# A change to a kernel

A Trainium2 kernel in raw Bass. Each change is traced through the code before it is run; then its result is given, and at the end why.

## The inputs

From the reference program:

~~~python
kernel_name = 'mk_xattn_ffn_d1_seqx_r4_d5b3d6'
~~~

The reference program's inputs, by name, type and shape:

~~~text
x: float32 [4, 512, 256]
ctx_1024: float32 [4, 512, 256]
L0_xattn_wq: float32 [256, 256]
L0_xattn_wk: float32 [256, 256]
L0_xattn_wv: float32 [256, 256]
L0_xattn_wo: float32 [256, 256]
L0_ffn_w1: float32 [4, 256, 1024]
L0_ffn_b1: float32 [4, 1024]
L0_ffn_w2: float32 [4, 1024, 256]
L0_ffn_b2: float32 [4, 256]
L0_ffn_wr: float32 [256, 4]
L0_ffn_br: float32 [4]
~~~

## The kernel

This version passes the check below. Parts that the changes do not touch are left out, as marked.

~~~python
import concourse.bass as bass
from concourse import mybir
from contextlib import ExitStack
F32 = mybir.dt.float32
F32R = mybir.dt.float32r
I32 = mybir.dt.int32
U32 = mybir.dt.uint32
ACT = mybir.ActivationFunctionType
ALU = mybir.AluOpType
X = mybir.AxisListType.X
P = 128
B, L, D = 4, 512, 256
NI = L // P
DC = D // P
# ... lines 15 to 17 left out
H, E = 1024, 4
HC = H // P
EPS = 1e-5
N = B * L
TS = 256
NS = TS // P
NT = (2 * N + E * (TS - 1)) // TS
# ... lines 25 to 27 left out
ROW = D + 1 + E
NOBODY = 2 * N
COLS = {}
# ... lines 31 to 34 left out
    COLS[_name] = (_at, _at + _n)
    _at += _n
NCONST = _at
def xattn_ffn_kernel(nc, x, ctx_in, wq, wk, wv, wo, w1, b1, w2, b2, wr, br, consts, out):
    with ExitStack() as stack:
        at = [16512]
        def place(name, shape, dt=F32):
            n = 4
            for s in shape[1:]:
                n *= s
            t = nc.alloc_sbuf_tensor_at(name, shape, dt, offset=at[0])
            at[0] += (n + 31) // 32 * 32
            return t
        def sem(name):
            return stack.enter_context(nc.semaphore(name))
        rows = nc.dram_tensor("rows_by_expert", (ROWS, ROW), F32)
        out_rows = out.rearrange("b t d -> (b t) d")
        ct = place("constants", [P, NCONST])
        def const(name, rows_=P):
            a, z = COLS[name]
            return ct[0:rows_, a:z]
        w1raw = place("w1raw", [P, E, DC, H])
        w2hi = place("w2hi", [P, E, HC, D], F32R)
        w2lo = place("w2lo", [P, E, HC, D], F32R)
        b1t = place("b1t", [P, E, HC])
        table = place("tile_table", [1, 2, NT], I32)
        fillrow = place("fill_row", [1, E], I32)
        sofar = place("chosen_so_far", [P, B * NI + 1, E])
        gam = place("gelu_b1", [P, E * HC])
        gamhi = place("gelu_b1_hi", [P, E * HC], F32R)
        gamlo = place("gelu_b1_lo", [P, E * HC], F32R)
# ... lines 66 to 72 left out
        prods = place("products", [P, 2, 4, D])
        fx = place("folded_x", [P, NI, D])
        fc = place("folded_ctx", [P, NI, D])
        fct = place("folding_ctx", [P, 2, D])
        cs = place("ctx_ring", [P, 2, NI, D])
        cross = place("cross_spectrum", [P, 2, 2, D])
        cwo = place("ctx_wo", [P, DC, 2, D])
        vwo = place("value_wo", [P, DC, 2, D])
        mixt = place("mix_t", [P, DC, P])
        evens = place("even_part", [P, DC, TS])
        corr = place("corr", [P, DC, L])
        xt2 = nc.alloc_sbuf_tensor_at("xhat_t", [P, DC, L], F32, offset=at[0] - DC * L * 4)
        wv_s = place("wv_s", [P, DC, D])
        wo_s = place("wo_s", [P, DC, D])
        wr_s = place("wr_s", [P, DC, E])
        br_s = place("br_s", [P, E])
        b1rows = place("b1rows", [E * HC, P])
        w2stage = place("w2_stage", [P, 2, D])
        stats = place("stats", [P, NI, 6])
        mv = place("mean_var", [P, NI, 2])
        rstd = place("rstd", [P, NI, 1])
        vare = place("var_eps", [P, NI, 1])
        nmr = place("neg_mean_rstd", [P, NI, 1])
        stats2 = place("stats2", [P, NI, 6])
        mv2 = place("mean_var2", [P, NI, 2])
        rstd2 = place("rstd2", [P, NI, 1])
        vare2 = place("var_eps2", [P, NI, 1])
        nmr2 = place("neg_mean_rstd2", [P, NI, 1])
# ... lines 101 to 134 left out
        at[0] = phases
        w1hi = place("w1hi", [P, 2, DC, H], F32R)
        w1lo = place("w1lo", [P, 2, DC, H], F32R)
        start_hs = at[0]
        hs = place("hidden", [P, HC, TS])
        kb = place("row_shift", [P, E, D])
        xhi = place("xhat_hi", [P, 2, DC, TS], F32R)
        xlo = place("xhat_lo", [P, 2, DC, TS], F32R)
# ... lines 143 to 148 stand in the diff
        hlo = place("hidden_lo", [P, 2, HC, TS], F32R)
        yk = place("y_shifted", [P, NS, D])
        yg = place("y_gated", [P, 2, NS, D])
        end_b = at[0]
        at[0] = start_hs
        b2b = place("b2_all", [P, E, D])
        ck = place("gelu_b1_w2", [P, E, D])
        assert at[0] <= start_hhi
# ... lines 157 to 167 stand in the diff
        s_dfull, s_dfree = sem("bank01_full"), sem("bank01_free")
        s_b1x, s_b1t = sem("b1_transposed"), sem("b1_copied")
        s_mv, s_rstd, s_xn, s_fx, s_fc = [sem(n) for n in ("x_stats", "x_rstd", "x_normed", "x_folded", "ctx_folded")]
        s_kq, s_kev, s_prod, s_cross = [sem(n) for n in ("kq_spectra", "k_copied", "kq_products", "cross_ready")]
        s_inv, s_even, s_corr, s_ntop, s_exp6, s_mix = [sem(n) for n in
            ("inverse_ready", "even_copied", "corr_ready", "neg_max_ready", "exp6_ready", "mix_ready")]
        s_cwo, s_cwoc, s_vwo, s_vwoc, s_mt, s_mtc, s_att, s_x1 = [sem(n) for n in
            ("ctx_wo_ready", "ctx_wo_copied", "value_wo_ready", "value_wo_copied", "mix_transposed", "mix_t_copied",
             "att_ready", "x1_ready")]
        s_mv2, s_rstd2, s_xhat, s_log, s_gap, s_exg = [sem(n) for n in
            ("x1_stats", "x1_rstd", "xhat_ready", "logits_ready", "gap_ready", "exp_gap_ready")]
        s_chosen, s_pre, s_rank, s_route, s_table = [sem(n) for n in
            ("chosen_ready", "prefix_ready", "prefix_read", "route_ready", "table_ready")]
        s_scat = [sem(f"scattered{i}") for i in range(2)]
        s_blank, s_fill, s_x1out = sem("blank_ready"), sem("padding_written"), sem("x1_written")
        s_dve, s_pool = sem("vector_step"), sem("gpsimd_step")
        s_gam, s_gamhi, s_gamlo, s_ck, s_kb = [sem(n) for n in
            ("gelu_b1_ready", "gelu_b1_hi_ready", "gelu_b1_lo_ready", "c_ready", "row_shift_ready")]
        s_xg = [sem(f"tile_in{i}") for i in range(2)]
        s_tr, s_xhi, s_xlo, s_w1hi, s_w1lo = [sem(n) for n in
# ... lines 188 to 199 stand in the diff
        KF = HC // 2
        def in_pairs(eng, tile, first, last):
            pairs = (last + 1 - first) // 2
# ... lines 203 to 210 left out
        def _(sp):
            def load_x(b):
                if b >= 2:
                    sp.wait_ge(s_fx, b - 1)
                sp.dma_start(xn[:, b % 2, :, :], x[b].rearrange("(i p) d -> p i d", p=P)).then_inc(s_xin[b % 2], 16)
            def load_residual(b):
                if b >= 2:
                    sp.wait_ge(s_x1out, 16 * (b - 1))
                    sp.wait_ge(s_xhat, b - 1)
                sp.dma_start(xs[:, b % 2, :, :], x[b].rearrange("(p i) d -> p i d", p=P)).then_inc(s_xres[b % 2], 16)
            def load_ctx(b):
                if b >= 2:
                    sp.wait_ge(s_fc, b - 1)
                    sp.wait_ge(s_cwo, 2 * (b - 1))
                sp.dma_start(cs[:, b % 2, :, :], ctx_in[b].rearrange("(i p) d -> p i d", p=P)).then_inc(s_cin[b % 2], 16)
            def load_w2(k):
                if k:
                    sp.wait_ge(s_w2, k)
# ... lines 229 to 241 stand in the diff
            sp.dma_start(wr_s[:, :, :], wr.rearrange("(c p) n -> p c n", p=P)).then_inc(s_wr, 16)
            sp.dma_start(br_s[:, :], br.partition_broadcast(P)).then_inc(s_wr, 16)
            load_residual(0)
            load_residual(1)
            for k in range(4):
                load_w2(k)
            sp.wait_ge(s_blank, 2)
            for k in range(SPARE):
                a = E * REGION + k * TS
                sp.dma_start(rows[a:a + TS, :].rearrange("(s p) c -> p s c", p=P), blank[:, :, :].broadcast_to((P, NS, ROW))).then_inc(s_fill, 16)
            for b in range(B):
                if b + 2 < B:
                    load_x(b + 2)
                    load_ctx(b + 2)
                sp.wait_ge(s_x1, b + 1)
                sp.dma_start(out[b].rearrange("(p i) d -> p i d", p=P), xs[:, b % 2, :, :]).then_inc(s_x1out, 16)
                if b + 2 < B:
                    load_residual(b + 2)
                if b < 3:
                    for k in range(4 * b + 4, 4 * b + 8):
                        load_w2(k)
            sp.wait_ge(s_x1, B)
            sp.dma_start(b2b[:, :, :], b2.partition_broadcast(P)).then_inc(s_b2, 16)
            sp.wait_ge(s_table, 1)
            for e in range(E):
                r = sp.value_load(fillrow[0:1, e:e + 1], min_val=e * REGION, max_val=e * REGION + N)
                sp.dma_start(rows[bass.ds(r, TS), :].rearrange("(s p) c -> p s c", p=P), blank[:, :, :].broadcast_to((P, NS, ROW))).then_inc(s_fill, 16)
            sp.wait_ge(s_fill, 16 * (SPARE + E))
            for r in range(2):
                sp.wait_ge(s_scat[r], 16 * 2 * NI * (B // 2))
            def load_tile(t, r, turn, first=False):
# ... lines 273 to 279 stand in the diff
            in_pairs(sp, load_tile, 2, NT - 1)
        @block.gpsimd
        def _(pool):
            n = [0]
            def step(ins):
                ins.then_inc(s_pool, 1)
                n[0] += 1
# ... lines 287 to 298 stand in the diff
                    pool.wait_ge(read, b)
                step(nc.gpsimd.tensor_scalar(v[:, :, :], src[:, :, 1:2], EPS, None, ALU.add))
                step(nc.gpsimd.tensor_tensor(r[:, :, :], v[:, :, :], mhalf[:, :, :], ALU.pow))
                step(nc.gpsimd.tensor_tensor(v[:, :, :], src[:, :, 0:1], r[:, :, :], ALU.mult))
                nc.gpsimd.tensor_scalar(m[:, :, :], v[:, :, :], -1.0, None, ALU.mult).then_inc(done, 1)
            def fold_ctx(b):
                pool.wait_ge(s_cin[b % 2], 16 * (b // 2 + 1))
                if b:
                    pool.wait_ge(s_dfull, use_of["front", b - 1, 1] + 1)
                c = cs[:, b % 2, :, :]
                step(nc.gpsimd.tensor_tensor(fct[:, :, :], c[:, 0:2, :], c[:, 2:4, :], ALU.add))
                nc.gpsimd.tensor_tensor(fc[:, 2:4, :], c[:, 0:2, :], c[:, 2:4, :], ALU.subtract)
                nc.gpsimd.tensor_tensor(fc[:, 0, :], fct[:, 0, :], fct[:, 1, :], ALU.add)
                step(nc.gpsimd.tensor_tensor(fc[:, 1, :], fct[:, 0, :], fct[:, 1, :], ALU.subtract))
                nc.gpsimd.memset(mhalf[:, :, :], -0.5).then_inc(s_fc, 1)
            def cross_spectrum(b):
                for eo in range(2):
                    pool.wait_ge(s_prod, 2 * b + eo + 1)
                    if b:
                        pool.wait_ge(s_inv, 2 * b)
                    pr = prods[:, eo, :, :]
                    if eo == 0:
                        step(nc.gpsimd.tensor_scalar(cross[:, 0, 0, :], pr[:, 1, :], const("NOTDC"), None, ALU.mult))
                        nc.gpsimd.tensor_tensor(cross[:, 0, 0, :], cross[:, 0, 0, :], pr[:, 0, :], ALU.add)
                        step(nc.gpsimd.tensor_tensor(cross[:, 0, 1, :], pr[:, 3, :], pr[:, 2, :], ALU.subtract))
                        nc.gpsimd.tensor_copy(cross[0:1, 0, 1, :], prods[0:1, 0, 1, :]).then_inc(s_cross, 1)
                    else:
                        nc.gpsimd.tensor_tensor(cross[:, 1, 0, :], pr[:, 0, :], pr[:, 1, :], ALU.add)
                        nc.gpsimd.tensor_tensor(cross[:, 1, 1, :], pr[:, 3, :], pr[:, 2, :], ALU.subtract).then_inc(s_cross, 1)
            def scatter(b):
                r = b % 2
                pool.wait_ge(s_route, b + 1)
                pool.wait_ge(s_xhat, b + 1)
                for k in range(2):
                    for i in range(NI):
                        pool.indirect_dma_start(
                            out=rows[:, :], out_offset=bass.IndirectOffsetOnAxis(ap=pos[:, b, k, i:i + 1], axis=0),
                            in_=pay[:, r, i, :], in_offset=None, bounds_check=ROWS - 1,
# ... lines 337 to 365 stand in the diff
                pool.wait_ge(s_w1hi, 2 * t + 2)
                if not first:
                    pool.wait_ge(s_h, HC * (t - 1))
                for c in range(DC):
                    nc.gpsimd.tensor_tensor(w1lo[:, r, c, :], w1raw[:, bass.ds(e, 1), c, :].rearrange("p a h -> p (a h)"),
                                            w1hi[:, r, c, :].bitcast(F32), ALU.subtract).then_inc(s_w1lo, 1)
            def add_rows(t, r, first=False):
                pool.wait_ge(s_meta, 2 * t + 2)
                if not first:
                    pool.wait_ge(s_hold, t)
# ... lines 376 to 381 left out
                nc.gpsimd.tensor_tensor(hold[:, 1:2], hold[:, 0:1], hold[:, 0:1], ALU.add).then_inc(s_hold, 1)
# ... lines 383 to 387 left out
            def tile(t, r, turn, edge=None):
                if edge != "last":
                    split_w1(t + 1, 1 - r, edge == "first")
                if edge != "first":
                    add_rows(t - 1, 1 - r, edge == "second")
# ... lines 393 to 399 stand in the diff
            tile(0, 0, 0, "first")
            tile(1, 1, 0, "second")
            in_pairs(pool, tile, 2, NT - 2)
            tile(NT - 1, (NT - 1) % 2, (NT - 1) // 2, "last")
# ... lines 404 to 406 left out
        def _(act):
            nc_act = nc.scalar.activation
# ... lines 409 to 413 left out
            def norm_x(b):
                normed(b, xn[:, b % 2, :, :], xn[:, b % 2, :, :], rstd, nmr, s_rstd, s_xn)
# ... lines 416 to 438 stand in the diff
                                  accum_out=sum6[:, 0, c, :])
                last.then_inc(s_exp6, 1)
            def values(b):
                for c in range(DC):
                    act.wait_ge(s_cwo, 2 * b + c + 1)
                    if b:
                        act.wait_ge(s_vwo, 2 * b)
                    nc_act(cwo[:, c, :, :], ps[:, INV + c, :], ACT.Copy).then_inc(s_cwoc, 1)
                for c in range(DC):
                    act.wait_ge(s_vwo, 2 * b + c + 1)
# ... lines 449 to 454 stand in the diff
                if b >= 2:
                    act.wait_ge(s_scat[b % 2], 16 * 2 * NI * (b // 2))
                normed(b, xs[:, b % 2, :, :], pay[:, b % 2, :, :], rstd2, nmr2, s_rstd2, s_xhat)
                for k in range(2):
                    from_bank(use_of["xhat", b, k], xt2[:, k, :])
            def exp_gap(b):
# ... lines 461 to 485 stand in the diff
                    act.wait_ge(s_h, HC * (t - 1))
                    act.wait_ge(s_w1lo, 2 * t - 2)
                for c in range(DC):
                    nc_act(w1hi[:, r, c, :], w1raw[:, bass.ds(e, 1), c, :].rearrange("p a h -> p (a h)"),
                           ACT.Copy).then_inc(s_w1hi, 1)
                nc_act(b1c[:, r, :], b1t[:, bass.ds(e, 1), :].rearrange("p a h -> p (a h)"), ACT.Copy).then_inc(s_b1c, 1)
            def split_x(t, r, first=False):
                act.wait_ge(s_tr, t + 1)
                if not first:
                    act.wait_ge(s_h, HC * (t - 1))
                nc_act(xhi[:, r, :, :], ps[:, XT, :], ACT.Copy).then_inc(s_xhi, 1)
            def gelus(t, r, first=False):
                act.wait_ge(s_b1c, t + 1)
                for h in range(HC):
                    act.wait_ge(s_h, HC * t + 2 * (h // 2) + 2)
                    if not first:
                        act.wait_ge(s_hlo, KF * (t - 1) + h // 2 + 1)
                    nc_act(hs[:, h, :], ps[:, HB + h // 2, (h % 2) * TS:(h % 2 + 1) * TS], ACT.Gelu,
                           bias=b1c[:, r, h:h + 1]).then_inc(s_gelu, 1)
# ... lines 505 to 509 left out
            act.wait_ge(s_x1, B)
# ... lines 511 to 515 left out
            tile(0, 0, 0, "first")
            in_pairs(act, tile, 1, NT - 2)
            tile(NT - 1, (NT - 1) % 2, (NT - 1) // 2, "last")
        @block.vector
        def _(dve):
            v = nc.vector
            n = [0]
            def step(ins):
                ins.then_inc(s_dve, 1)
                n[0] += 1
                dve.wait_ge(s_dve, n[0])
# ... lines 527 to 535 left out
            def stats_x(b):
                dve.wait_ge(s_xin[b % 2], 16 * (b // 2 + 1))
                moments(b, xn[:, b % 2, :, :], stats, mv, s_rstd, s_mv)
            def fold_x(b):
                dve.wait_ge(s_xn, b + 1)
                if b:
                    dve.wait_ge(s_dfull, use_of["front", b - 1, 3] + 1)
                a = xn[:, b % 2, :, :]
                step(v.tensor_tensor(fx[:, 2:4, :], a[:, 0:2, :], a[:, 2:4, :], ALU.subtract))
# ... lines 545 to 550 stand in the diff
                    dve.wait_ge(s_kev, 2 * b + eo + 1)
                    if b:
                        dve.wait_ge(s_cross, 2 * b - 1 + eo)
                    q = ps[:, QEV + 2 * eo, :].rearrange("p (r c) -> p r c", r=2)
                    v.tensor_tensor(prods[:, eo, 0:2, :], q, ks[:, eo, :, :], ALU.mult)
                    v.tensor_tensor(prods[:, eo, 2:4, :], q, ks[:, eo, ::-1, :], ALU.mult).then_inc(s_prod, 1)
            def top_lags(b):
                for c in range(DC):
                    dve.wait_ge(s_even, 2 * b + c + 1)
                    if b:
                        dve.wait_ge(s_log, b)
                    odd = ps[:, INV + c, TS:2 * TS]
                    v.tensor_tensor(corr[:, c, 0:TS], evens[:, c, :], odd, ALU.add)
                    v.tensor_tensor(corr[:, c, TS:L], evens[:, c, :], odd, ALU.subtract).then_inc(s_corr, 1)
                for c in range(DC):
                    dve.wait_ge(s_corr, 2 * b + c + 1)
# ... lines 567 to 591 left out
            def add_att(b):
# ... lines 593 to 595 left out
                v.tensor_tensor(xb, ps[:, ATT:ATT + 2, :].rearrange("p a n -> p (a n)"), xb, ALU.add).then_inc(s_x1, 1)
                dve.wait_ge(s_x1, b + 1)
                moments(b, xs[:, b % 2, :, :], stats2, mv2, s_rstd2, s_mv2)
            def choose(b):
                dve.wait_ge(s_log, b + 1)
# ... lines 601 to 607 left out
                v.tensor_tensor(gap[:, :], best[:, :, 1], best[:, :, 0], ALU.subtract).then_inc(s_gap, 1)
# ... lines 609 to 621 left out
            def route(b):
                r = b % 2
                dve.wait_ge(s_pre, b + 1)
                v.tensor_tensor(rank[:, :, :], ps[:, LOG, 64:64 + NI * E].rearrange("p (i e) -> p i e", e=E),
                                const("REGION").rearrange("p (i e) -> p i e", e=E), ALU.add).then_inc(s_rank, 1)
                dve.wait_ge(s_rank, b + 1)
# ... lines 628 to 639 left out
                step(v.tensor_tensor(gate[:, :], exg[:, :], den[:, 1, :], ALU.mult))
                v.tensor_tensor(gsplit[:, 0, :, :], onehot[:, 0, :, :], den[:, 1, :].unsqueeze(2).broadcast_to((P, NI, E)), ALU.mult)
# ... lines 642 to 648 stand in the diff
                step(v.tensor_copy(scr[:, 0, :], scri[:, 1, :]))
                tiles, ends, jump = scr[:, 0, :], scr[:, 1, :], scr[:, 2, :]
# ... lines 651 to 657 left out
                step(v.tensor_tensor(gd[:, :, :], ge[:, :, :], jump.unsqueeze(2).broadcast_to((1, E, NT)), ALU.mult))
                step(v.tensor_reduce(tbf[:, 1, :], gd[:, :, :].rearrange("p e t -> p t e"), X, ALU.add))
# ... lines 660 to 688 stand in the diff
            step(v.tensor_tensor(ck[:, :, :].rearrange(flat), ps[:, CB:CB + 2, :].rearrange("p a n -> p (a n)"),
                                 b2b[:, :, :].rearrange(flat), ALU.add))
            v.tensor_tensor(kb[:, :, :], b2b[:, :, :], ck[:, :, :], ALU.subtract)
            step(v.tensor_reduce(csum[:, :], ck[:, :, :].rearrange("p e d -> p d e"), X, ALU.add))
            v.tensor_tensor(kb[:, :, :], kb[:, :, :], csum[:, :].unsqueeze(1).broadcast_to((P, E, D)), ALU.add).then_inc(s_kb, 1)
            def split_x(t, r):
                dve.wait_ge(s_xhi, t + 1)
                v.tensor_tensor(xlo[:, r, :, :].rearrange("p c n -> p (c n)"), ps[:, XT, :],
                                xhi[:, r, :, :].rearrange("p c n -> p (c n)").bitcast(F32), ALU.subtract).then_inc(s_xlo, 1)
            def split_h(t, r, early=False):
                if not early:
                    dve.wait_ge(s_f2, 2 * t - 2)
                for q in range(KF):
                    dve.wait_ge(s_gelu, HC * t + 2 * q + 2)
                    v.tensor_copy(hhi[:, r, 2 * q:2 * q + 2, :], hs[:, 2 * q:2 * q + 2, :]).then_inc(s_hhi, 1)
                    dve.wait_ge(s_hhi, KF * t + q + 1)
                    v.tensor_tensor(hlo[:, r, 2 * q:2 * q + 2, :], hs[:, 2 * q:2 * q + 2, :],
                                    hhi[:, r, 2 * q:2 * q + 2, :].bitcast(F32), ALU.subtract).then_inc(s_hlo, 1)
            def shift_y(t, first=False):
                e = dve.value_load(table[0:1, 0, bass.ds(t, 1)], min_val=0, max_val=E - 1)
                for s in range(NS):
                    dve.wait_ge(s_f2, 2 * t + s + 1)
                    if not first:
# ... lines 712 to 732 stand in the diff
            in_pairs(dve, tile, 2, NT - 2)
            tile(NT - 1, (NT - 1) % 2, (NT - 1) // 2, "last")
            shift_y(NT - 1)
        @block.tensor
        def _(pe):
            mm = nc.tensor.matmul
# ... lines 739 to 743 left out
            def front(b):
                for src, f, ready in ((0, fc, s_fc), (1, fx, s_fx)):
                    pe.wait_ge(ready, b + 1)
                    for c in range(DC):
                        bank = take_bank(use_of["front", b, 2 * src + c])
                        w = slice(c * P, (c + 1) * P)
                        quarters = bank[:, 0:2 * P].rearrange("p (r h n) -> p r h n", r=2, h=2)
                        mm(quarters[:, :, 0, :], f[:, 0, w], const("F_AA"), start=True, stop=True)
                        mm(quarters[:, :, 1, :], f[:, 1, w], const("F_AB"), start=True, stop=True)
                        for k in range(2):
                            last = mm(bank[:, 2 * P:4 * P], f[:, 2 + k, w],
                                      const("F_B")[:, k * D:(k + 1) * D], start=(k == 0), stop=(k == 1))
                        last.then_inc(s_dfull, 1)
            def project(b):
                pe.wait_ge(s_dfree, use_of["front", b, 3] + 1)
                for eo in range(2):
                    for src, w in ((0, wk_s), (1, wq_s)):
                        bk = KEV + 2 * eo + src
                        if b:
                            if src == 1:
                                pe.wait_ge(s_prod, 2 * b - 1 + eo)
                            elif eo == 1:
# ... lines 766 to 775 stand in the diff
                                          spec[:, src, c, (2 * eo + ri) * P:(2 * eo + ri + 1) * P], w[:, c, :],
                                          start=(c == 0), stop=(c == DC - 1))
                        last.then_inc(s_kq, 1)
            def inverse(b):
# ... lines 780 to 785 stand in the diff
                        dst = ps[:, INV + c, eo * TS:(eo + 1) * TS]
                        mm(dst, cross[:, eo, 0, w], const(g0), start=True, stop=False)
                        last = mm(dst, cross[:, eo, 1, w], const(g1), start=False, stop=True)
# ... lines 789 to 796 stand in the diff
                                      cs[:, b % 2, 2 * half + k, c * P:(c + 1) * P], wo_s[:, k, :],
                                      start=(k == 0), stop=(k == 1))
                    last.then_inc(s_cwo, 1)
                for c in range(DC):
# ... lines 801 to 804 left out
                    last.then_inc(s_vwo, 1)
# ... lines 806 to 816 left out
            def logits(b):
                pe.wait_ge(s_xhat, b + 1)
                for c in range(DC):
                    bank = take_bank(use_of["xhat", b, c])
                    for i in range(NI):
# ... lines 822 to 828 stand in the diff
                                  start=(c == 0), stop=(c == DC - 1))
                last.then_inc(s_log, 1)
            def prefix(b):
                pe.wait_ge(s_chosen, b + 1)
                dst = ps[:, LOG, 64:64 + NI * E]
                mm(dst, const("TRI"), chosen[:, :, :].rearrange("p i e -> p (i e)"), start=True, stop=False)
# ... lines 835 to 863 stand in the diff
                dst = ps[:, CB + e // 2, (e % 2) * D:(e % 2 + 1) * D]
                for h in range(HC):
                    j = e * HC + h
                    for k, (g, w) in enumerate(((gamhi, w2hi), (gamhi, w2lo), (gamlo, w2hi))):
                        last = mm(dst, g[:, j:j + 1].broadcast_to((P, P)), w[:, e, h, :],
                                  start=(h == 0 and k == 0), stop=(h == HC - 1 and k == 2))
            last.then_inc(s_ck, 1)
            def transpose_tile(t, r, turn, first=False):
                pe.wait_ge(s_xg[r], 16 * (turn + 1))
# ... lines 873 to 879 left out
            def up(t, r, first=False):
                pe.wait_ge(s_xlo, t + 1)
                pe.wait_ge(s_w1lo, 2 * t + 2)
                for h in range(HC):
                    if not first:
                        pe.wait_ge(s_gelu, HC * (t - 1) + 2 * (h // 2) + 2)
# ... lines 886 to 915 left out
            pe.wait_ge(s_x1, B)
            tile(0, 0, 0, "first")
            pe.wait_ge(s_kb, 1)
            tile(1, 1, 0, "second")
            in_pairs(pe, tile, 2, NT - 2)
            tile(NT - 1, (NT - 1) % 2, (NT - 1) // 2, "last")
# ... lines 922 to 977 left out
~~~

## The check

Each version is built for the chip and then run in the instruction-level simulator with its race detector on. The run must end, and the outputs must be finite and agree with the reference within bounds. A version can fail by a data race, a semaphore race, a deadlock, NaN or inf, wrong values, a read of memory that it has not written, or a refusal by the build. The simulator fills memory that was never written with NaN and refuses most reads of bytes that still belong to an earlier tile.

## Change 1, to the kernel above

~~~diff
--- before.py
+++ after.py
@@ -143,6 +143,7 @@
         b1c = place("b1_tile", [P, 2, HC])
         idt = place("tokens_tile", [P, 2, NS, 1], I32)
         gt = place("gates_tile", [P, 2, NS, 1])
+        meta = place("rows_meta", [P, 2, NS, ROW - D])
         xg = place("rows_in", [P, 2, NS, ROW])
         start_hhi = at[0]
         hhi = place("hidden_hi", [P, 2, HC, TS], F32R)
@@ -157,11 +158,12 @@
         assert max(end_a, end_b) <= nc.sbuf_usable_end
         ps = stack.enter_context(nc.psum_tensor("banks", [P, 8, L], F32))
         SPEC, KEV, QEV, KOD, INV = 0, 2, 3, 4, 6
-        ATT, LOG, CNT = 4, 2, 2
+        ATT, LOG = 4, 7
         XT, HB, YB, CB = 0, 1, 5, 6
         s_cst, s_wqk, s_wvo, s_wr, s_b1, s_b2, s_w1 = [sem(n) for n in
-            ("const_in", "wq_wk_in", "wv_wo_in", "wr_br_in", "b1_in", "b2_in", "w1_in")]
-        s_w2in, s_w2 = sem("w2_stage_in"), sem("w2_split")
+            ("rest_of_constants_in", "wq_wk_in", "wv_wo_in", "wr_br_in", "b1_in", "b2_in", "w1_in")]
+        s_fwd = sem("forward_transform_in")
+        s_w2in, s_w2hi, s_w2 = sem("w2_stage_in"), sem("w2_hi_ready"), sem("w2_split")
         s_xin = [sem(f"x_in{i}") for i in range(2)]
         s_xres = [sem(f"residual_in{i}") for i in range(2)]
         s_cin = [sem(f"ctx_in{i}") for i in range(2)]
@@ -188,12 +190,12 @@
             ("tile_transposed", "xhat_hi_ready", "xhat_lo_ready", "w1_hi_ready", "w1_lo_ready")]
         s_b1c, s_h, s_gelu, s_hhi, s_hlo, s_f2 = [sem(n) for n in
             ("b1_tile_ready", "hidden_sums", "gelu_ready", "hidden_hi_ready", "hidden_lo_ready", "expert_out")]
-        s_hold = sem("wait_step_done")
+        s_hold, s_taken = sem("wait_step_done"), sem("meta_taken")
         s_yk, s_yg, s_meta, s_add = [sem(n) for n in ("y_shifted_ready", "y_gated_ready", "meta_ready", "added")]
-        uses = [("front", 0, k) for k in range(4)]
+        uses = [("front", b, k) for b in range(2) for k in range(4)]
         for b in range(B):
-            if b + 1 < B:
-                uses += [("front", b + 1, k) for k in range(4)]
+            if b + 2 < B:
+                uses += [("front", b + 2, k) for k in range(4)]
             uses += [("xhat", b, k) for k in range(2)]
         use_of = {u: n for n, u in enumerate(uses)}
         NUSE = len(uses)
@@ -229,13 +231,15 @@
                 e, h = k // 4, 2 * (k % 4)
                 sp.dma_start(w2stage[:, :, :],
                              w2[e, h * P:(h + 2) * P, :].rearrange("(h p) d -> p h d", p=P)).then_inc(s_w2in, 16)
+            fwd = COLS["G_RE"][0]
             load_x(0)
-            sp.dma_start(ct[:, :], consts).then_inc(s_cst, 16)
             load_ctx(0)
+            sp.dma_start(ct[:, 0:fwd], consts[:, 0:fwd]).then_inc(s_fwd, 16)
             sp.dma_start(wk_s[:, :, :], wk.rearrange("(c p) n -> p c n", p=P)).then_inc(s_wqk, 16)
             sp.dma_start(wq_s[:, :, :], wq.rearrange("(c p) n -> p c n", p=P)).then_inc(s_wqk, 16)
             load_x(1)
             load_ctx(1)
+            sp.dma_start(ct[:, fwd:NCONST], consts[:, fwd:NCONST]).then_inc(s_cst, 16)
             sp.dma_start(wv_s[:, :, :], wv.rearrange("(c p) n -> p c n", p=P)).then_inc(s_wvo, 16)
             sp.dma_start(wo_s[:, :, :], wo.rearrange("(c p) n -> p c n", p=P)).then_inc(s_wvo, 16)
             sp.dma_start(b1rows[:, :], b1.rearrange("e (h p) -> (e h) p", p=P)).then_inc(s_b1, 16)
@@ -273,7 +277,7 @@
                 a = sp.value_load(table[0:1, 1, bass.ds(t, 1)], min_val=0, max_val=ROWS - TS)
                 if not first:
                     sp.wait_ge(s_tr, t - 1)
-                    sp.wait_ge(s_meta, 2 * t - 2)
+                    sp.wait_ge(s_taken, t - 1)
                 sp.dma_start(xg[:, r, :, :], rows[bass.ds(a, TS), :].rearrange("(s p) c -> p s c", p=P)).then_inc(s_xg[r], 16)
             load_tile(0, 0, 0, True)
             load_tile(1, 1, 0, True)
@@ -287,12 +291,6 @@
                 pool.wait_ge(s_pool, n[0])
             def load_w1(e):
                 pool.dma_start(w1raw[:, e, :, :], w1[e].rearrange("(c p) h -> p c h", p=P)).then_inc(s_w1, 16)
-            def split_w2(k):
-                pool.wait_ge(s_w2in, 16 * (k + 1))
-                e, h = k // 4, 2 * (k % 4)
-                step(nc.gpsimd.tensor_copy(w2hi[:, e, h:h + 2, :], w2stage[:, :, :]))
-                nc.gpsimd.tensor_tensor(w2lo[:, e, h:h + 2, :], w2stage[:, :, :], w2hi[:, e, h:h + 2, :].bitcast(F32),
-                                        ALU.subtract).then_inc(s_w2, 1)
             def rsqrt(b, src, v, r, m, ready, done, read):
                 pool.wait_ge(ready, b + 1)
                 if b:
@@ -337,29 +335,29 @@
                             oob_is_err=True).then_inc(s_scat[r], 16)
             step(nc.gpsimd.memset(mhalf[:, :, :], -0.5))
             step(nc.gpsimd.memset(hold[:, :], 0.0))
-            load_w1(0)
             fold_ctx(0)
             rsqrt(0, mv, vare, rstd, nmr, s_mv, s_rstd, s_xn)
+            load_w1(0)
+            fold_ctx(1)
+            rsqrt(1, mv, vare, rstd, nmr, s_mv, s_rstd, s_xn)
+            load_w1(1)
             step(nc.gpsimd.memset(blank[:, :, :], 0.0))
             nc.gpsimd.memset(blank[:, :, D:D + 1].bitcast(I32), NOBODY).then_inc(s_blank, 1)
             nc.gpsimd.memset(sofar[:, 0, :], 0.0).then_inc(s_blank, 1)
-            fold_ctx(1)
-            rsqrt(1, mv, vare, rstd, nmr, s_mv, s_rstd, s_xn)
-            load_w1(1)
             cross_spectrum(0)
             for b in range(B):
-                if b < 2:
+                if b + 1 < B:
+                    cross_spectrum(b + 1)
+                if b + 2 < B:
                     load_w1(b + 2)
-                for k in range(4 * b, 4 * b + 4):
-                    split_w2(k)
-                    if k % 4 == 1:
-                        rsqrt(b, mv2, vare2, rstd2, nmr2, s_mv2, s_rstd2, s_xhat)
-                        if b + 1 < B:
-                            cross_spectrum(b + 1)
-                if b + 2 < B:
                     rsqrt(b + 2, mv, vare, rstd, nmr, s_mv, s_rstd, s_xn)
                     fold_ctx(b + 2)
-                scatter(b)
+                if b == B - 1:
+                    scatter(b - 1)
+                rsqrt(b, mv2, vare2, rstd2, nmr2, s_mv2, s_rstd2, s_xhat)
+                if 0 < b < B - 1:
+                    scatter(b - 1)
+            scatter(B - 1)
             last_token = pool.to_reg(N - 1)
             def split_w1(t, r, first=False):
                 e = pool.value_load(table[0:1, 0, bass.ds(t, 1)], min_val=0, max_val=E - 1)
@@ -393,7 +391,6 @@
             pool.wait_ge(s_x1, B)
             pool.wait_ge(s_table, 1)
             pool.wait_ge(s_w1, 16 * E)
-            split_w1(0, 0, True)
             for q in range(2):
                 pool.wait_ge(s_scat[q], 16 * 2 * NI * (B // 2))
             pool.wait_ge(s_x1out, 16 * B)
@@ -416,23 +413,28 @@
             def from_bank(use, dst):
                 act.wait_ge(s_dfull, use + 1)
                 nc_act(dst, ps[:, SPEC + use % 2, :], ACT.Copy).then_inc(s_dfree, 1)
-            def front(b):
+            def front(b, src):
                 if b:
                     act.wait_ge(s_kq, 4 * b)
-                for k in range(4):
+                for k in (2 * src, 2 * src + 1):
                     from_bank(use_of["front", b, k], spec[:, k // 2, k % 2, :])
+            def split_w2(k):
+                act.wait_ge(s_w2in, 16 * (k + 1))
+                e, h = k // 4, 2 * (k % 4)
+                nc_act(w2hi[:, e, h:h + 2, :], w2stage[:, :, :], ACT.Copy).then_inc(s_w2hi, 1)
             def copy_k(b):
                 for eo in range(2):
                     act.wait_ge(s_kq, 4 * b + 2 * eo + 1)
                     if b:
                         act.wait_ge(s_prod, 2 * b - 1 + eo)
                     nc_act(ks[:, eo, :, :], ps[:, KEV + 2 * eo, :], ACT.Copy).then_inc(s_kev, 1)
-            def evens_exp(b):
+            def evens_copy(b):
                 for c in range(DC):
                     act.wait_ge(s_inv, 2 * b + c + 1)
                     if b:
                         act.wait_ge(s_corr, 2 * b - 1 + c)
                     nc_act(evens[:, c, :], ps[:, INV + c, 0:TS], ACT.Copy).then_inc(s_even, 1)
+            def exp_top(b):
                 act.wait_ge(s_ntop, b + 1)
                 for c in range(DC):
                     last = nc_act(ex6[:, c, 0:KTOP], top[:, c, 0:KTOP], ACT.Exp, bias=ntop[:, c, :],
@@ -449,6 +451,7 @@
                     if b:
                         act.wait_ge(s_att, b)
                     nc_act(vwo[:, c, :, :], ps[:, ATT + c, :], ACT.Copy).then_inc(s_vwoc, 1)
+            def copy_mix(b):
                 act.wait_ge(s_mt, b + 1)
                 nc_act(mixt[:, :, :], ps[:, INV, 0:D], ACT.Copy).then_inc(s_mtc, 1)
             def norm_x1(b):
@@ -461,25 +464,47 @@
                 act.wait_ge(s_gap, b + 1)
                 nc_act(exg[:, :], gap[:, :], ACT.Exp).then_inc(s_exg, 1)
             norm_x(0)
+            front(0, 0)
+            front(0, 1)
+            norm_x(1)
+            copy_k(0)
+            front(1, 0)
+            front(1, 1)
             act.wait_ge(s_b1x, 1)
             nc_act(b1t[:, :, :], ps[:, INV + 1, 0:E * HC], ACT.Copy).then_inc(s_b1t, 1)
-            front(0)
-            norm_x(1)
-            copy_k(0)
-            for b in range(B):
-                evens_exp(b)
-                if b + 1 < B:
-                    front(b + 1)
-                values(b)
-                if b + 1 < B:
-                    copy_k(b + 1)
-                norm_x1(b)
-                if b + 2 < B:
-                    norm_x(b + 2)
-                exp_gap(b)
+            act.wait_ge(s_b1t, 1)
             nc_act(gam[:, :], b1t[:, :, :], ACT.Gelu).then_inc(s_gam, 1)
             act.wait_ge(s_gam, 1)
             nc_act(gamhi[:, :], gam[:, :], ACT.Copy).then_inc(s_gamhi, 1)
+            split_w2(0)
+            evens_copy(0)
+            exp_top(0)
+            k = 1
+            for b in range(B):
+                if b + 1 < B:
+                    copy_k(b + 1)
+                    split_w2(k)
+                    k += 1
+                values(b)
+                if b + 2 < B:
+                    norm_x(b + 2)
+                copy_mix(b)
+                if b + 1 < B:
+                    evens_copy(b + 1)
+                if b + 2 < B:
+                    front(b + 2, 0)
+                if b + 1 < B:
+                    exp_top(b + 1)
+                    split_w2(k)
+                    k += 1
+                if b + 2 < B:
+                    front(b + 2, 1)
+                norm_x1(b)
+                for _ in range(3 if b < B - 1 else 0):
+                    split_w2(k)
+                    k += 1
+                exp_gap(b)
+            assert k == 4 * E
             def split_w1(t, r, first=False):
                 e = act.value_load(table[0:1, 0, bass.ds(t, 1)], min_val=0, max_val=E - 1)
                 if not first:
@@ -545,6 +570,11 @@
                 step(v.tensor_tensor(a[:, 0:2, :], a[:, 0:2, :], a[:, 2:4, :], ALU.add))
                 v.tensor_tensor(fx[:, 0, :], a[:, 0, :], a[:, 1, :], ALU.add)
                 v.tensor_tensor(fx[:, 1, :], a[:, 0, :], a[:, 1, :], ALU.subtract).then_inc(s_fx, 1)
+            def split_w2(k):
+                dve.wait_ge(s_w2hi, k + 1)
+                e, h = k // 4, 2 * (k % 4)
+                v.tensor_tensor(w2lo[:, e, h:h + 2, :], w2stage[:, :, :], w2hi[:, e, h:h + 2, :].bitcast(F32),
+                                ALU.subtract).then_inc(s_w2, 1)
             def products(b):
                 for eo in range(2):
                     dve.wait_ge(s_kq, 4 * b + 2 * eo + 2)
@@ -642,7 +672,7 @@
                 step(v.tensor_tensor(gsplit[:, 1, :, :], onehot[:, 1, :, :], gate[:, :].unsqueeze(2).broadcast_to((P, NI, E)), ALU.mult))
                 v.tensor_tensor(pay[:, r, :, D + 1:ROW], gsplit[:, 0, :, :], gsplit[:, 1, :, :], ALU.add).then_inc(s_route, 1)
             def tile_table():
-                cnt = ps[0:1, CNT, 96:96 + E]
+                cnt = ps[0:1, LOG, 96:96 + E]
                 v.tensor_scalar(scri[:, 0, :], cnt, float(TS - 1), None, ALU.add)
                 step(v.tensor_tensor(fillrow[:, :], cnt, const("REGION", 1)[:, 0:E], ALU.add))
                 step(v.tensor_scalar(scri[:, 1, :], scri[:, 0, :], 8, None, ALU.arith_shift_right))
@@ -660,29 +690,43 @@
                 step(v.scalar_tensor_tensor(tbf[:, 2, :], const("TILE", 1), float(TS), tbf[:, 1, :], ALU.mult, ALU.add))
                 v.tensor_copy(table[:, 0, :], tbf[:, 0, :])
                 v.tensor_copy(table[:, 1, :], tbf[:, 2, :]).then_inc(s_table, 1)
-            dve.wait_ge(s_cst, 16)
             v.memset(lg[:, :, :], -3.0e38)
             stats_x(0)
             fold_x(0)
             stats_x(1)
+            products(0)
             fold_x(1)
-            products(0)
             dve.wait_ge(s_blank, 2)
             dve.wait_ge(s_wr, 32)
+            dve.wait_ge(s_cst, 16)
+            top_lags(0)
+            dve.wait_ge(s_gamhi, 1)
+            v.tensor_tensor(gamlo[:, :], gam[:, :], gamhi[:, :].bitcast(F32), ALU.subtract).then_inc(s_gamlo, 1)
+            split_w2(0)
+            k = 1
             for b in range(B):
-                top_lags(b)
+                if b + 1 < B:
+                    products(b + 1)
+                if b:
+                    route(b - 1)
+                if b + 2 < B:
+                    stats_x(b + 2)
+                if b + 1 < B:
+                    split_w2(k)
+                    k += 1
+                if b + 2 < B:
+                    fold_x(b + 2)
                 add_att(b)
                 if b + 1 < B:
-                    products(b + 1)
-                if b + 2 < B:
-                    stats_x(b + 2)
+                    top_lags(b + 1)
+                    split_w2(k)
+                    k += 1
                 choose(b)
-                if b + 2 < B:
-                    fold_x(b + 2)
-                route(b)
+                for _ in range(3 if b < B - 1 else 0):
+                    split_w2(k)
+                    k += 1
+            route(B - 1)
             tile_table()
-            dve.wait_ge(s_gamhi, 1)
-            v.tensor_tensor(gamlo[:, :], gam[:, :], gamhi[:, :].bitcast(F32), ALU.subtract).then_inc(s_gamlo, 1)
             dve.wait_ge(s_ck, 1)
             dve.wait_ge(s_b2, 16)
             flat = "p e d -> p (e d)"
@@ -712,21 +756,33 @@
                         dve.wait_ge(s_yg, 2 * t - 1 + s)
                     v.tensor_tensor(yk[:, s, :], ps[:, YB + s, 0:D], kb[:, bass.ds(e, 1), :].rearrange("p a d -> p (a d)"),
                                     ALU.add).then_inc(s_yk, 1)
-            def take_meta(t, r, turn, first=False):
-                e = dve.value_load(table[0:1, 0, bass.ds(t, 1)], min_val=0, max_val=E - 1)
+            def take_in(t, r, turn, first=False):
                 dve.wait_ge(s_xg[r], 16 * (turn + 1))
                 if not first:
+                    dve.wait_ge(s_meta, 2 * t - 2)
+                v.tensor_copy(meta[:, r, :, :], xg[:, r, :, D:ROW]).then_inc(s_taken, 1)
+            def pass_meta(t, r, first=False):
+                e = dve.value_load(table[0:1, 0, bass.ds(t, 1)], min_val=0, max_val=E - 1)
+                dve.wait_ge(s_taken, t + 1)
+                if not first:
                     dve.wait_ge(s_add, 32 * (t - 1))
-                v.tensor_copy(idt[:, r, :, :], xg[:, r, :, D:D + 1].bitcast(I32)).then_inc(s_meta, 1)
-                v.tensor_copy(gt[:, r, :, :], xg[:, r, :, bass.ds(e + (D + 1), 1)]).then_inc(s_meta, 1)
+                v.tensor_copy(idt[:, r, :, :], meta[:, r, :, 0:1].bitcast(I32)).then_inc(s_meta, 1)
+                v.tensor_copy(gt[:, r, :, :], meta[:, r, :, bass.ds(e + 1, 1)]).then_inc(s_meta, 1)
             def tile(t, r, turn, edge=None):
                 if edge != "last":
+                    take_in(t + 1, 1 - r, turn + r, edge == "first")
                     split_x(t + 1, 1 - r)
                 split_h(t, r, edge in ("first", "second"))
                 if edge != "first":
                     shift_y(t - 1, edge == "second")
-                take_meta(t, r, turn, edge in ("first", "second"))
+                pass_meta(t, r, edge in ("first", "second"))
+            e = dve.value_load(table[0:1, 0, 0:1], min_val=0, max_val=E - 1)
+            for c in range(DC):
+                dve.wait_ge(s_w1hi, c + 1)
+                v.tensor_tensor(w1lo[:, 0, c, :], w1raw[:, bass.ds(e, 1), c, :].rearrange("p a h -> p (a h)"),
+                                w1hi[:, 0, c, :].bitcast(F32), ALU.subtract).then_inc(s_w1lo, 1)
             dve.wait_ge(s_kb, 1)
+            take_in(0, 0, 0, True)
             split_x(0, 0)
             tile(0, 0, 0, "first")
             tile(1, 1, 0, "second")
@@ -766,10 +822,8 @@
                                 pe.wait_ge(s_kev, 2 * b)
                             else:
                                 pe.wait_ge(s_kev, 2 * b - 1)
-                            if eo == 1:
-                                pe.wait_ge(s_x1, b)
-                            elif src == 0 and b >= 2:
-                                pe.wait_ge(s_rank, b - 1)
+                            if eo == 1 and b >= 2:
+                                pe.wait_ge(s_x1, b - 1)
                         for ri in range(2):
                             for c in range(DC):
                                 last = mm(ps[:, bk, ri * D:(ri + 1) * D],
@@ -780,6 +834,8 @@
                 pe.wait_ge(s_cross, 2 * b + 2)
                 if b:
                     pe.wait_ge(s_mtc, b)
+                if b >= 2:
+                    pe.wait_ge(s_rank, b - 1)
                 for c in range(DC):
                     w = slice(c * P, (c + 1) * P)
                     for eo, (g0, g1) in enumerate((("G_RE", "G_IE"), ("G_RO", "G_IO"))):
@@ -789,8 +845,11 @@
                     last.then_inc(s_inv, 1)
             def values(b):
                 pe.wait_ge(s_corr, 2 * b + 2)
-                pe.wait_ge(s_prod, 2 * b + 2)
-                for c in range(DC):
+                if b + 1 < B:
+                    pe.wait_ge(s_prod, 2 * b + 4)
+                for c in range(DC):
+                    if c == 1 and b:
+                        pe.wait_ge(s_rank, b)
                     for half in range(2):
                         for k in range(2):
                             last = mm(ps[:, INV + c, half * D:(half + 1) * D],
@@ -822,7 +881,7 @@
                         last = nc.tensor.transpose(bank[:, i * P:(i + 1) * P], pay[:, b % 2, i, c * P:(c + 1) * P], ident)
                     last.then_inc(s_dfull, 1)
                 pe.wait_ge(s_dfree, use_of["xhat", b, 1] + 1)
-                pe.wait_ge(s_kev, 2 * min(b + 1, B - 1) + 1)
+                pe.wait_ge(s_corr, 2 * min(b + 2, B))
                 for i in range(NI):
                     for c in range(DC):
                         last = mm(ps[:, LOG, i * E:(i + 1) * E], xt2[:, c, i * P:(i + 1) * P], wr_s[:, c, :],
@@ -835,29 +894,33 @@
                 last = mm(dst, const("ONES"), sofar[:, NI * b:NI * (b + 1), :].rearrange("p i e -> p (i e)"),
                           start=False, stop=True)
                 if b == B - 1:
-                    last = mm(ps[:, CNT, 96:96 + E], const("ONES"), sofar[:, B * NI, :], start=True, stop=True)
+                    last = mm(ps[:, LOG, 96:96 + E], const("ONES"), sofar[:, B * NI, :], start=True, stop=True)
                 last.then_inc(s_pre, 1)
+            pe.wait_ge(s_fwd, 16)
+            front(0)
+            pe.wait_ge(s_wqk, 32)
+            project(0)
+            front(1)
             pe.wait_ge(s_cst, 16)
             pe.wait_ge(s_b1, 16)
             nc.tensor.transpose(ps[:, INV + 1, 0:E * HC], b1rows[:, :], const("IDENT", E * HC)[:, 0:E * HC]).then_inc(s_b1x, 1)
-            front(0)
-            pe.wait_ge(s_wqk, 32)
-            project(0)
             pe.wait_ge(s_b1t, 1)
+            inverse(0)
             pe.wait_ge(s_wvo, 32)
             pe.wait_ge(s_wr, 32)
-            inverse(0)
             for b in range(B):
                 if b + 1 < B:
-                    front(b + 1)
+                    project(b + 1)
+                if b:
+                    prefix(b - 1)
                 values(b)
                 attend(b)
                 if b + 1 < B:
-                    project(b + 1)
+                    inverse(b + 1)
+                if b + 2 < B:
+                    front(b + 2)
                 logits(b)
-                if b + 1 < B:
-                    inverse(b + 1)
-                prefix(b)
+            prefix(B - 1)
             pe.wait_ge(s_w2, 4 * E)
             pe.wait_ge(s_gamlo, 1)
             for e in range(E):
~~~

### Trace

1. The diff, hunk by hunk.
 - SBUF: new `meta` [P,2,NS,5], 80 bytes a partition.
 - PSUM: `LOG` moves from bank 2 to bank 7, and `CNT` merges into it. Constants split over `s_fwd` and `s_cst`; `s_w2hi` is new.
 - `s_taken` is new. `uses` now has front(0) and front(1) first, then front(b+2).
 - SP: `consts` loads in two parts and `load_tile` waits on `s_taken`.
 - Pool: loses `split_w2` and `split_w1(0)`; its batch loop is reordered.
 - ACT: gains `split_w2` (w2hi); `front`, `evens`, `exp` and `copy_mix` are split and reordered.
 - DVE: gains `split_w2` (w2lo, `s_w2`), a new batch order, `take_in`/`pass_meta`, and the w1lo of tile 0.
 - PE: new batch order and new waits on `s_rank`, `s_corr`, `s_prod` and `s_x1`.

2. `meta`. NS = 2 and ROW-D = 5, so 2\*2\*5\*4 = 80 bytes, placed as 96. `take_in` writes columns D:ROW, and `pass_meta` reads column 0 as I32 and column `e+1` after `s_taken >= t+1`. The old column D+1+e is column e+1 here, so the index agrees. Slot reuse for tile t waits `s_meta >= 2t-2`, which is the two reads of tile t-2 finished. This closes.

3. Bank rotation. `uses` gives front(0) uses 0-3, front(1) 4-7, front(2) 8-11, xhat(0) 12-13. PE issues front(0), front(1), then front(2) and logits(0). ACT reads front(0), front(1), front(2), then `norm_x1(0)`. Both follow the same order, so the rotation agrees.

4. Banks 4 and 5 (KOD/QOD and ATT). project(b) with eo=1 waits `s_x1 >= b-1`, which covers attend(b-2), the last one issued before it. values(b) waits `s_prod >= 2b+4`, so products(b+1) has drained both banks, and the copies of K come before the products. For b=3 the skipped wait was met as `s_prod >= 8` in values(2). This closes.

5. Bank 7 in the batch loop. logits(b) waits `s_corr >= 2*min(b+2,B)`, so inverse(b+1) has been read. values(b) at c=1 waits `s_rank >= b`, so the ranks of batch b-1 have been read. Each of these closes.

6. Bank 7 after the loop. prefix(3) writes columns 64:80 and 96:100. PE then waits `s_w2 >= 16` and `s_gamlo >= 1` and runs the `ck` matmuls. At e=2, `CB + e // 2` is 7 with columns 0:256. DVE reads the ranks in route(3) and `cnt = ps[0:1, LOG, 96:96 + E]` in `tile_table()`. Does either wait follow those reads? The 16th `s_w2` increment comes in the b=2 trip (1 + 5 per trip for three trips), and gamlo comes before the loop, so neither does. No other wait stands between prefix(3) and e=2. A data race with wrong counts is possible here, if the run gets that far.

7. The w2 ring. SP issues, before its batch loop, `for k in range(4): load_w2(k)`, where `load_w2` does `if k: sp.wait_ge(s_w2, k)`. The waits are s_w2 >= 1, 2, 3. Only afterwards does the b=0 trip call `load_x(2)` and `load_ctx(2)`. The diff leaves that order alone. `s_w2` is now incremented only by the DVE `split_w2`.

8. DVE by hand. Before its loop: stats_x(0), fold_x(0), stats_x(1), products(0), fold_x(1), top_lags(0), gamlo, split_w2(0). `s_w2` becomes 1, so `load_w2(1)` is issued and SP stops at `load_w2(2)` on s_w2 >= 2. Trip b=0: products(1), no route, then `stats_x(b + 2)`, and only after it `split_w2(1)`.

9. What does stats_x(2) need? `dve.wait_ge(s_xin[b % 2], 16 * (b // 2 + 1))` is s_xin[0] >= 32. load_x(0) gave 16. The other 16 come from load_x(2), which SP issues only after load_w2(3). SP is at load_w2(2), waiting for s_w2 = 2. DVE gives that in split_w2(1), which stands behind stats_x(2). Each waits on the other.

10. Can another increment break the cycle? `s_w2` has no other source, since the Pool version that raised it from a separate queue is removed. In the unchanged program Pool ran splits 0 to 3 before rsqrt(2), and DVE's wait for x(2) held none of them back. s_xin[0] is raised only by `load_x` of even b. The waits are unconditional, so timing does not matter.

11. ACT has the same ordering: `norm_x(2)` stands before `split_w2(2)`, while load_x(2) waits for s_w2 >= 3. This is a second cycle over k=2, so moving DVE alone would not free it.

12. Is the start of the program reachable without an earlier fault? PE waits `s_fwd` before front(0), and front(0), front(1) need `fc` and `fx`. fold_ctx(1) waits for front(0) use 1 and fold_x(1) for use 3, both issued before any dependence on them. products(0) before fold_x(1) needs project(0), which follows front(0) only. ACT runs front(0,0), front(0,1), norm_x(1), copy_k(0). norm_x(1) needs Pool's rsqrt(1), which follows fold_ctx(1) and stats_x(1). These are all available. The b1 transpose uses bank 7, and inverse(0) waits `s_b1t`. No earlier stop or race shows in the printed lines.

13. w1lo of tile 0. DVE now raises `s_w1lo` by 2, and Pool raises it for tile 1. PE's `s_w1lo >= 2` stands after `s_xlo >= 1`, which DVE raises after its w1lo writes, so the data is ordered. Two sources now share one semaphore, and this lies far after batch 0.

14. Weighing. The cycle SP `load_w2(2)` -> DVE `split_w2(1)` -> `stats_x(2)` -> `load_x(2)` is certain on every schedule and is met in the first trip. The bank 7 race of step 6 and the shared semaphore of step 13 lie beyond it and are not reached. The forecast is that the run hangs, with SP waiting on `w2_split` and the vector engine on `x_in0`.

Verdict before the run: it deadlocks (chance of passing: 2 in 100).

### Result

The version failed with a data race.

~~~text
RaceCondition: Single-core race (core 0)
READ(constants_49) without proper synchronization with prior op WRITE(constants_49) that updates rest_of_constants_in to 16, but this READ only waited on rest_of_constants_in >= 0. The prior op is SDMA packets on HWDGE queue of SP (qSPDynamicHW) engines 0,1,2,3,4,5,6,7,8,9,10,11,12,13,14,15 (#7 on engine 0).
Prior Instruction I-154 :  SP DMACopy out=[dt.float32@constants_49_set+768:[[2377, 128], [1, 1609]]] in=[dt.float32@in_constants_set+768:[[2377, 128], [1, 1609]]] queue=qSPDynamicHW mode=Copy oob_is_err=True cce_op=AluOpType.bypass single_packet=False ant_dge_precooked=True  update:S[rest_of_constants_in]+=16
Current Instruction I-431 :  PL TensorScalarPtr wait:S[kq_products]>=1 out=[dt.float32@cross_spectrum_71_set:[[1024, 128], [1, 256]]] in=[dt.float32@products_66_set+256:[[2048, 128], [1, 256]], dt.float32@constants_49_set+2321:[[2377, 128], [1, 1]]] op0=AluOpType.mult reverse0=False op1=AluOpType.bypass reverse1=False apply_transpose=False is_tensor_scalar_addr=False is_scalar_tensor_tensor=False is_tensor_tensor_scan=False negate_second_output=False  update:S[gpsimd_step]++1
~~~

## Trying a fix

I-431, the pool `NOTDC` multiply in `cross_spectrum(0)`, reads column 2321 of `constants_49` after `kq_products` >= 1 only. I-154, SP's DMA of columns 768 to 2376, raises `rest_of_constants_in`. The change put DVE's opening `s_cst` wait behind `products(0)` and PE's behind `front(1)`, so `s_prod` no longer carries this load. A pool wait covers every batch. Further ordering slips need mending: SP's early `load_w2(2)` closes the cycle of steps 7 to 11; `top_lags(1)` waits for `logits(0)`, which waits for `s_corr` >= 4, because `xt2` lies on `corr`. `cwo` is free from the `s_vwo` wait until the next `values`, hence a home for `xt2`. Bank 7 needs `s_table` before `ck`; pool also gets a wait for DVE's two `s_w1lo` increments.

~~~diff
--- before.py
+++ after.py
@@ -78,9 +78,9 @@
         cross = place("cross_spectrum", [P, 2, 2, D])
         cwo = place("ctx_wo", [P, DC, 2, D])
+        xt2 = nc.alloc_sbuf_tensor_at("xhat_t", [P, DC, L], F32, offset=at[0] - DC * L * 4)
         vwo = place("value_wo", [P, DC, 2, D])
         mixt = place("mix_t", [P, DC, P])
         evens = place("even_part", [P, DC, TS])
         corr = place("corr", [P, DC, L])
-        xt2 = nc.alloc_sbuf_tensor_at("xhat_t", [P, DC, L], F32, offset=at[0] - DC * L * 4)
         wv_s = place("wv_s", [P, DC, D])
         wo_s = place("wo_s", [P, DC, D])
@@ -248,5 +248,5 @@
             load_residual(0)
             load_residual(1)
-            for k in range(4):
+            for k in range(2):
                 load_w2(k)
             sp.wait_ge(s_blank, 2)
@@ -258,4 +258,6 @@
                     load_x(b + 2)
                     load_ctx(b + 2)
+                if b < B - 1:
+                    load_w2(5 * b + 2)
                 sp.wait_ge(s_x1, b + 1)
                 sp.dma_start(out[b].rearrange("(p i) d -> p i d", p=P), xs[:, b % 2, :, :]).then_inc(s_x1out, 16)
@@ -263,5 +265,5 @@
                     load_residual(b + 2)
                 if b < 3:
-                    for k in range(4 * b + 4, 4 * b + 8):
+                    for k in range(5 * b + 3, min(5 * b + 7, 4 * E)):
                         load_w2(k)
             sp.wait_ge(s_x1, B)
@@ -345,4 +347,5 @@
             nc.gpsimd.memset(blank[:, :, D:D + 1].bitcast(I32), NOBODY).then_inc(s_blank, 1)
             nc.gpsimd.memset(sofar[:, 0, :], 0.0).then_inc(s_blank, 1)
+            pool.wait_ge(s_cst, 16)
             cross_spectrum(0)
             for b in range(B):
@@ -392,4 +395,5 @@
             pool.wait_ge(s_table, 1)
             pool.wait_ge(s_w1, 16 * E)
+            pool.wait_ge(s_w1lo, DC)
             for q in range(2):
                 pool.wait_ge(s_scat[q], 16 * 2 * NI * (B // 2))
@@ -588,6 +592,4 @@
                 for c in range(DC):
                     dve.wait_ge(s_even, 2 * b + c + 1)
-                    if b:
-                        dve.wait_ge(s_log, b)
                     odd = ps[:, INV + c, TS:2 * TS]
                     v.tensor_tensor(corr[:, c, 0:TS], evens[:, c, :], odd, ALU.add)
@@ -924,4 +926,5 @@
             pe.wait_ge(s_w2, 4 * E)
             pe.wait_ge(s_gamlo, 1)
+            pe.wait_ge(s_table, 1)
             for e in range(E):
                 dst = ps[:, CB + e // 2, (e % 2) * D:(e % 2 + 1) * D]
~~~

The pool wait orders every `NOTDC` read after the load. SP issues stages 0 and 1, then 2 to 6, 7 to 11 and 12 to 15, matching five splits a trip. `xt2` and `cwo` are each 4096 bytes, so the space total is unchanged, and `exp_gap` orders their reuse. The added `s_table` and `s_w1lo` waits precede no work that their producers need. The main risk is a left-out read, or a phase tile lying over `cwo`; passing is somewhat likely. Chance of passing: 58 in 100.

The patched version failed with a data race.

~~~text
RaceCondition: Single-core race (core 0)
WRITE(b1_tile_133) without proper synchronization with prior op READ(b1_tile_133) which is Activation instruction #132, but this WRITE is only synchronized with Activation instructions through #128.
Prior Instruction I-1191 : ACT Activation wait:S[hidden_sums]>=2 out=[dt.float32@hidden_129_set:[[2048, 128], [1, 256]]] in=[dt.float32@banks_set+512:[[4096, 128], [1, 256]], dt.float32@b1_tile_133_set:[[16, 128], [1, 1]], 1, 0] func=ActivationFunctionType.Gelu  update:S[gelu_ready]++1
Current Instruction I-1263 : ACT Activation out=[dt.float32@b1_tile_133_set:[[16, 128], [1, 8]]] in=[dt.float32@b1t_53_set:R[Activation_tmp_1261][[32, 128], [1, 8]], 0, 1, 0] func=ActivationFunctionType.Copy  update:S[b1_tile_ready]++1
~~~

### A second try, on top of the first

The first try's faults are gone: the run now reaches the expert tiles, where another line of the change shows. I-1263 is `split_w1(2)` writing slot 0 of `b1_tile`; I-1191 is the first Gelu of tile 0, reading that slot as bias. It is Activation #132, while the write is ordered only through #128. `split_w1` waits for `s_h` >= 8 and `s_w1lo` >= 2 at t = 2, and neither follows a Gelu of tile 0. Before the change `load_tile(2)` waited for `s_meta` >= 2, raised after `split_h(0)` had waited for every Gelu; `s_xg` and `s_tr` likely carried that to ACT. `s_taken` >= 1 comes earlier. ACT therefore has to wait on `s_gelu` itself: tiles 0 to t-2 give HC * (t - 1). Restoring `s_meta` in SP would undo the early load.

~~~diff
--- before.py
+++ after.py
@@ -515,4 +515,5 @@
                     act.wait_ge(s_h, HC * (t - 1))
                     act.wait_ge(s_w1lo, 2 * t - 2)
+                    act.wait_ge(s_gelu, HC * (t - 1))
                 for c in range(DC):
                     nc_act(w1hi[:, r, c, :], w1raw[:, bass.ds(e, 1), c, :].rearrange("p a h -> p (a h)"),
~~~

At t = 2 the wait is for 8 increments, all from Gelus issued earlier on ACT, so it orders the slot's reads and adds no cycle. The printed slots of `xhi`, `xlo`, `w1hi`, `w1lo`, `hhi` and `meta` have waits of their own that follow their readers. A left-out wait in the tile phase may also have leaned on the old `s_meta` chain, which is the remaining risk; passing is more likely than not. Chance of passing: 77 in 100.

The patched version passed the check.

The run confirms the set of patches, though not on a chip. No run tested the `xt2`, stage order, `s_table` or `s_w1lo` hunks alone. Both reported races are cured by waits that follow the missing event. The `s_gelu` wait also holds the `w1hi` copies, though only the `b1c` copy needs it and could carry it. Pool now waits for DVE's `w1lo` of tile 0. The `s_xg` and `s_tr` link was a guess at left-out lines.

## Why change 1 failed

Before the change DVE began with `dve.wait_ge(s_cst, 16)` and PE waited on it ahead of `front(0)`, so `s_prod` implied that all constants had landed.

The deciding rule is in the message and in the Trainium skill's DMA page: only the full completion count shows that a DMA's data has landed. The wq and wk completions on the same queue say nothing of this load, which was issued after them. On a chip Pool could therefore read stale bytes as the `NOTDC` factor, so harm is possible. No chip run shows it.

The second race has its own rule, which the race detector applies: a slot may be written again by an engine only after a wait, a chain of waits or an explicit drain that follows the slot's last reader, also where reader and writer are on one engine. No run shows that this one would do harm on a chip. Taking `s_meta` out of `load_tile` likely removed such a wait for `b1c`, a tile that the changed line does not name; the rest of that chain lies in left-out lines.

The trace in hindsight. Step 12 went wrong: "No earlier stop or race shows in the printed lines." It followed `fc`, `fx` and the banks, but never listed who reads `ct` past `fwd`. Step 1 had noted the split.

The cycle of steps 7 to 11 does follow from the code, but lies after the `NOTDC` read; it was not run. Step 14's forecast of a hang, and the verdict, were therefore wrong about how the version would fail. The patched version issues fewer w2 loads ahead of `load_x(2)`.

Step 5 closed on `s_corr` too early. `logits(0)` waits `s_corr >= 4`, while `top_lags(1)` waits `s_log >= 1`: another cycle, not run. The patched version drops that `s_log` wait and moves `xt2` onto `cwo`.

Step 2 closed `meta` for its own slots, but did not ask what else the old `s_meta` wait in `load_tile` had ordered. That is the likely source of the second race.

For step 6's bank 7 hazard the patched version waits for `s_table`, and for step 13's two sources Pool waits for DVE's increments of `s_w1lo`. Neither was reported by a run.

To carry over. When one load is split over two semaphores and the waits are moved later, list every reader of the second part on every engine, and check that its own wait, or a chain of waits, still implies that part's full completion count. When a wait is replaced by an earlier one, also list the other tiles whose reuse it ordered.
